# A change to a kernel

A Trainium2 kernel in raw Bass. Each change is traced through the code before it is run; then its result is given, and at the end why.

## The inputs

From the reference program:

~~~python
kernel_name = 'mk_rec_standalone_d1_rec_r8_21c91a'
~~~

The reference program's inputs, by name, type and shape:

~~~text
r_dense: float32 [512, 13]
r_sparse_idx: int32 [512, 26]
L0_rec_emb_tables: float32 [26, 12500, 64]
L0_rec_dw1: float32 [13, 64]
L0_rec_db1: float32 [64]
L0_rec_dw2: float32 [64, 64]
L0_rec_db2: float32 [64]
L0_rec_ow1: float32 [2079, 512]
L0_rec_ob1: float32 [512]
L0_rec_ow2: float32 [512, 256]
L0_rec_ob2: float32 [256]
L0_rec_ow3: float32 [256, 128]
L0_rec_ob3: float32 [128]
L0_rec_ow4: float32 [128, 1]
L0_rec_ob4: float32 [1]
~~~

## The kernel

This version passes the check below.

~~~python
from contextlib import ExitStack
import concourse.bass as bass
from concourse import mybir
B = 512
NF = 26
V = 12500
D = 64
ND = 13
NE = NF + 1
H1, H2, H3 = 512, 256, 128
P = 128
TILES = B // P
FIELD_CHUNKS = NF // 2
QUAD = 32
SLOTS = 7
QUAD_SLOTS = [6, 6, 7, 7]
PLACES = 4 * SLOTS
DENSE_PLACE = SLOTS - 1
IDLE_PLACE = 2 * SLOTS - 1
SPARSE_PLACES = [SLOTS * q + s for q in range(4) for s in range(QUAD_SLOTS[q])]
ONES_ROW = PLACES
CHUNKS = FIELD_CHUNKS + SLOTS
W_FIRST = 4
W_GROUP = 2
W_GROUPS = CHUNKS // W_GROUP
W_RING = 5
FREE_AT = {0: 4, 8: 8, 16: 12, 24: 13}
HALF = P // 2
GRPS = HALF // 4
AHEAD = 5
LAG = 3
LEFT = range(FIELD_CHUNKS - LAG, FIELD_CHUNKS)
FIRST, LAST = 0, TILES - 1
DENSE_X, DENSE_W1, DENSE_W2, DENSE_B1, DENSE_B2 = 0, B, B + D, B + 2 * D, B + 2 * D + 1
DENSE_COLS = B + 2 * D + 2
IDENT, OW2, OW3 = 0, P, P + 4 * H2
OW4 = OW3 + 2 * H3
OB2, OB3, OB4 = OW4 + 1, OW4 + 3, OW4 + 4
SMALL_COLS = OW4 + 5
F32 = mybir.dt.float32
F32R = mybir.dt.float32r
I32 = mybir.dt.int32
ACT = mybir.ActivationFunctionType
ALU = mybir.AluOpType
def build(nc, idx, tables, dense_pack, small_pack, w1, out):
    with ExitStack() as ctx:
        def sb(name, shape, dt=F32):
            return ctx.enter_context(nc.sbuf_tensor(name, shape, dt))
        def ps(name, shape):
            return ctx.enter_context(nc.psum_tensor(name, shape, F32))
        def sem(name):
            return ctx.enter_context(nc.semaphore(name))
        idx_raw = sb("idx_raw", [P, TILES, NF], I32)
        idx_wrap = sb("idx_wrap", [P, TILES, NF], I32)
        idx_pos = sb("idx_pos", [P, TILES, NF], I32)
        idx_lim = sb("idx_lim", [P, TILES, NF], I32)
        table_base = sb("table_base", [P, TILES, NF], I32)
        rows = sb("rows", [P, TILES, NF], I32)
        tile_rows = sb("tile_rows", [P, 2, NF], I32)
        gathered = sb("gathered", [P, NF, D])
        dense_sb = sb("dense_sb", [D, DENSE_COLS])
        small = sb("small", [P, SMALL_COLS])
        dense_h = sb("dense_h", [D, B])
        dense_emb = sb("dense_emb", [D, B])
        w_raw = sb("w_raw", [P, W_RING, W_GROUP, H1])
        w_hi = sb("w_hi", [P, CHUNKS, H1], F32R)
        w_lo = sb("w_lo", [P, CHUNKS, H1], F32R)
        emb = sb("emb", [P, PLACES, P])
        x_hi = sb("x_hi", [P, FIELD_CHUNKS, P], F32R)
        x_lo = sb("x_lo", [P, FIELD_CHUNKS, P], F32R)
        pairs = sb("pairs", [P, SLOTS, P])
        p_hi = sb("p_hi", [P, SLOTS, P], F32R)
        p_lo = sb("p_lo", [P, SLOTS, P], F32R)
        z1 = sb("z1", [P, H1])
        z1t = sb("z1t", [P, H1 // P, P])
        z2t = sb("z2t", [P, H2 // P, P])
        z3t = sb("z3t", [P, P])
        y = sb("y", [1, B])
        ident = small[:, IDENT:IDENT + P]
        ow2 = small[:, OW2:OW2 + 4 * H2].rearrange("p (k n) -> p k n", k=4)
        ow3 = small[:, OW3:OW3 + 2 * H3].rearrange("p (k n) -> p k n", k=2)
        ow4 = small[:, OW4:OW4 + 1]
        turned = [ps(f"turned{i}", [P, 512]) for i in range(2)]
        acc = ps("acc", [P, H1])
        inter = [ps(f"inter{i}", [P, 512]) for i in range(2)]
        bank_a, bank_b = (ps(f"bank_{x}", [P, 512]) for x in "ab")
        dense_mm1, dense_mm2 = bank_a[0:D, :], bank_b[0:D, :]
        z1_turned = [bank_a[:, 0:2 * P], bank_b[:, 0:2 * P]]
        z2_ps = [bank_a[:, 0:P], bank_b[:, 0:P]]
        z3_ps = bank_a[:, 0:P]
        y_ps = bank_b[0:1, 0:P]
        idx_in = sem("idx_in")
        base_made = sem("base_made")
        idx_step = sem("idx_step")
        rows_ready = sem("rows_ready")
        rows_done = sem("rows_done")
        dense_in = sem("dense_in")
        small_in = sem("small_in")
        w_in = [sem(f"w_in{i}") for i in range(W_RING)]
        w_hi_done = sem("w_hi_done")
        w_lo_done = sem("w_lo_done")
        dense_mm = sem("dense_mm")
        dense_act = sem("dense_act")
        ones_set = sem("ones_set")
        chunk_in = [sem(f"chunk_in{c}") for c in range(FIELD_CHUNKS)]
        chunk_free = sem("chunk_free")
        hi_done = sem("hi_done")
        raw_done = sem("raw_done")
        pool_went_on = sem("pool_went_on")
        pe_went_on = sem("pe_went_on")
        lo_done = sem("lo_done")
        dense_placed = sem("dense_placed")
        inter_done = sem("inter_done")
        moved_act = sem("moved_act")
        moved_dve = sem("moved_dve")
        p_hi_done = sem("p_hi_done")
        p_lo_done = sem("p_lo_done")
        acc_done = sem("acc_done")
        z1_done = sem("z1_done")
        z1_turn = sem("z1_turn")
        z1t_done = sem("z1t_done")
        z2_mm = sem("z2_mm")
        z2_act = sem("z2_act")
        z2_dve = sem("z2_dve")
        z3_mm = sem("z3_mm")
        z3_act = sem("z3_act")
        y_mm = sem("y_mm")
        y_done = sem("y_done")
        y_out = sem("y_out")
        block = ctx.enter_context(nc.Block())
        SPLIT_SLOTS = [(0, 2), (2, 4), (4, SLOTS)]
        PARTS = len(SPLIT_SLOTS)
        def place(s):
            return SPARSE_PLACES[s]
        def move(copy, k, quads):
            for j in quads:
                for q in range(4):
                    top = QUAD_SLOTS[q]
                    src = inter[k][QUAD * j:QUAD * j + PLACES, 0:GRPS * PLACES] \
                        .rearrange("p (n g) -> p n g", g=PLACES)[:, :, SLOTS * q:SLOTS * q + top]
                    dst = pairs[QUAD * q:QUAD * q + PLACES, 0:top, HALF * k:HALF * (k + 1)] \
                        .rearrange("p s (n j) -> p n s j", j=4)[:, :, :, j]
                    last = copy(dst, src)
            return last
        @block.sync
        def _(sp):
            sp.dma_start(idx_raw[:], idx).then_inc(idx_in, 16)
            for g in range(W_GROUPS):
                if g >= W_RING:
                    sp.wait_ge(w_lo_done, g - W_RING + 1)
                sp.dma_start(w_raw[:, g % W_RING], w1[:, g * W_GROUP:(g + 1) * W_GROUP, :]) \
                  .then_inc(w_in[g % W_RING], 16)
            sp.wait_ge(y_done, TILES)
            sp.dma_start(out, y[:]).then_inc(y_out, 16)
            sp.wait_ge(y_out, 16)
        @block.gpsimd
        def _(pool):
            nc.gpsimd.iota(table_base[:], pattern=[[0, TILES], [V, NF]], base=0,
                           channel_multiplier=0).then_inc(base_made, 1)
            with pool.Fori(0, TILES // 2) as pair:
                for half in range(2):
                    t = pair * 2 + half
                    pool.wait_ge(rows_ready, t + 1)
                    for s in range(NF):
                        c = s // 2
                        if s in FREE_AT:
                            pool.wait_ge(chunk_free, t * FIELD_CHUNKS + FREE_AT[s])
                            pool.sem_inc(pool_went_on, 1)
                        pool.indirect_dma_start(
                            out=gathered[:, s, :], out_offset=None, in_=tables,
                            in_offset=bass.IndirectOffsetOnAxis(ap=tile_rows[:, half, s:s + 1], axis=0),
                        ).then_inc(chunk_in[c], 16)
        @block.tensor
        def _(pe):
            pe.sem_inc(chunk_free, FIELD_CHUNKS)
            pe.wait_ge(dense_in, 16)
            nc.tensor.matmul(dense_mm1, dense_sb[0:ND, DENSE_W1:DENSE_W1 + D],
                             dense_sb[0:ND, DENSE_X:DENSE_X + B], start=True, stop=True).then_inc(dense_mm, 1)
            pe.wait_ge(dense_act, 1)
            nc.tensor.matmul(dense_mm2, dense_sb[:, DENSE_W2:DENSE_W2 + D],
                             dense_h[:], start=True, stop=True).then_inc(dense_mm, 1)
            pe.wait_ge(small_in, 16)
            def product(hi, lo, chunk, first=False, last=False):
                nc.tensor.matmul(acc[:], hi, w_hi[:, chunk, :], start=first, stop=False)
                nc.tensor.matmul(acc[:], hi, w_lo[:, chunk, :], start=False, stop=False)
                return nc.tensor.matmul(acc[:], lo, w_hi[:, chunk, :], start=False, stop=last)
            def turn(t, c):
                pe.wait_ge(chunk_in[c], t * 32 + 32)
                if c >= 2:
                    pe.wait_ge(raw_done, t * NF + 2 * (c - 1))
                nc.tensor.transpose(turned[c % 2][:, 0:P], gathered[:, 2 * c:2 * c + 2, :]
                                    .rearrange("p f d -> p (f d)"), ident).then_inc(chunk_free, 1)
            def field_product(t, c):
                if c not in LEFT:
                    pe.wait_ge(lo_done, t * FIELD_CHUNKS + c + 1)
                product(x_hi[:, c, :], x_lo[:, c, :], c, first=(c == 0))
            def interactions(t):
                pe.wait_ge(raw_done, (t + 1) * NF)
                pe.wait_ge(dense_placed, t + 1)
                pe.sem_inc(pe_went_on, 1)
                for b in range(P):
                    k, j, n = b // HALF, b % 4, b % HALF // 4
                    mm = nc.tensor.matmul(inter[k][QUAD * j:QUAD * j + PLACES, n * PLACES:(n + 1) * PLACES],
                                          emb[0:D, :, b], emb[0:D, :, b], start=True, stop=True)
                    if b % HALF == HALF - 1:
                        mm.then_inc(inter_done, 1)
                        if k == 0:
                            pe.wait_ge(lo_done, (t + 1) * FIELD_CHUNKS)
                        for c in [LEFT[:1], LEFT[1:]][k]:
                            field_product(t, c)
            def pair_product(t, part):
                pe.wait_ge(p_lo_done, t * PARTS + part + 1)
                for s in range(*SPLIT_SLOTS[part]):
                    mm = product(p_hi[:, s, :], p_lo[:, s, :], FIELD_CHUNKS + s, last=(s == SLOTS - 1))
                if part == PARTS - 1:
                    mm.then_inc(acc_done, 1)
            def z1_to_features(t):
                for k in range(H1 // P):
                    if k % 2 == 0:
                        pe.wait_ge(z1_done, t * 2 + k // 2 + 1)
                    mm = nc.tensor.transpose(z1_turned[k // 2][:, k % 2 * P:(k % 2 + 1) * P],
                                             z1[:, k * P:(k + 1) * P], ident)
                    if k % 2:
                        mm.then_inc(z1_turn, 1)
            def layer2(t):
                for m in range(H2 // P):
                    for k in range(H1 // P):
                        if m == 0 and k % 2 == 0:
                            pe.wait_ge(z1t_done, t * 2 + k // 2 + 1)
                        mm = nc.tensor.matmul(z2_ps[m], ow2[:, k, m * P:(m + 1) * P],
                                              z1t[:, k, :], start=(k == 0), stop=(k == H1 // P - 1))
                    mm.then_inc(z2_mm, 1)
            def layer3(t):
                pe.wait_ge(z2_act, t + 1)
                nc.tensor.matmul(z3_ps, ow3[:, 0, :], z2t[:, 0, :], start=True, stop=False)
                pe.wait_ge(z2_dve, t + 1)
                nc.tensor.matmul(z3_ps, ow3[:, 1, :], z2t[:, 1, :], start=False, stop=True) \
                  .then_inc(z3_mm, 1)
            def layer4(t):
                pe.wait_ge(z3_act, t + 1)
                nc.tensor.matmul(y_ps, ow4, z3t[:], start=True, stop=True).then_inc(y_mm, 1)
            for c in range(AHEAD):
                turn(0, c)
            for c in range(AHEAD):
                pe.wait_ge(w_lo_done, c // W_GROUP + 1)
                field_product(0, c)
            pe.wait_ge(w_lo_done, W_GROUPS)
            with pe.Fori(0, LAST) as t:
                for c in range(AHEAD, FIELD_CHUNKS):
                    turn(t, c)
                    if AHEAD <= c - LAG:
                        field_product(t, c - LAG)
                interactions(t)
                turn(t + 1, 0)
                turn(t + 1, 1)
                pair_product(t, 0)
                turn(t + 1, 2)
                pair_product(t, 1)
                turn(t + 1, 3)
                pair_product(t, 2)
                z1_to_features(t)
                field_product(t + 1, 0)
                turn(t + 1, 4)
                field_product(t + 1, 1)
                layer2(t)
                field_product(t + 1, 2)
                layer3(t)
                field_product(t + 1, 3)
                layer4(t)
                field_product(t + 1, 4)
            for c in range(AHEAD, FIELD_CHUNKS):
                turn(LAST, c)
                if AHEAD <= c - LAG:
                    field_product(LAST, c - LAG)
            interactions(LAST)
            for part in range(PARTS):
                pair_product(LAST, part)
            z1_to_features(LAST)
            layer2(LAST)
            layer3(LAST)
            layer4(LAST)
        @block.scalar
        def _(act):
            act.dma_start(dense_sb[:], dense_pack).then_inc(dense_in, 16)
            act.dma_start(small[:], small_pack).then_inc(small_in, 16)
            act.wait_ge(dense_mm, 1)
            nc.scalar.activation(dense_h[:], dense_mm1, ACT.Relu,
                                 bias=dense_sb[:, DENSE_B1:DENSE_B1 + 1]).then_inc(dense_act, 1)
            act.wait_ge(dense_mm, 2)
            nc.scalar.activation(dense_emb[:], dense_mm2, ACT.Relu,
                                 bias=dense_sb[:, DENSE_B2:DENSE_B2 + 1]).then_inc(dense_act, 1)
            def weights_hi(g):
                act.wait_ge(w_in[g % W_RING], 16 * (g // W_RING + 1))
                nc.scalar.activation(w_hi[:, g * W_GROUP:(g + 1) * W_GROUP, :], w_raw[:, g % W_RING],
                                     ACT.Copy).then_inc(w_hi_done, 1)
            for g in range(W_FIRST):
                weights_hi(g)
            act.wait_ge(small_in, 16)
            def raw(t, c):
                bank = turned[c % 2]
                act.wait_ge(chunk_free, t * FIELD_CHUNKS + FIELD_CHUNKS + c + 1)
                nc.scalar.activation(emb[:, place(2 * c), :], bank[:, 0:P], ACT.Copy).then_inc(raw_done, 1)
                nc.scalar.activation(emb[0:D, place(2 * c + 1), :], bank[D:P, 0:P], ACT.Copy) \
                  .then_inc(raw_done, 1)
            def moves(t):
                for k in range(2):
                    act.wait_ge(inter_done, t * 2 + k + 1)
                    move(lambda dst, src: nc.scalar.activation(dst, src, ACT.Copy), k, (0, 1)) \
                        .then_inc(moved_act, 1)
                act.wait_ge(moved_act, t * 2 + 2)
                act.wait_ge(moved_dve, t * 2 + 2)
            def pairs_hi(part):
                part = slice(*SPLIT_SLOTS[part])
                nc.scalar.activation(p_hi[:, part, :], pairs[:, part, :], ACT.Copy).then_inc(p_hi_done, 1)
            def z1_relu(t):
                act.wait_ge(acc_done, t + 1)
                for k in range(2):
                    half = slice(k * H1 // 2, (k + 1) * H1 // 2)
                    nc.scalar.activation(z1[:, half], acc[:, half], ACT.Relu).then_inc(z1_done, 1)
            def z2_z3_relu(t):
                act.wait_ge(z2_mm, t * 2 + 1)
                nc.scalar.activation(z2t[:, 0, :], z2_ps[0], ACT.Relu,
                                     bias=small[:, OB2:OB2 + 1]).then_inc(z2_act, 1)
                act.wait_ge(z3_mm, t + 1)
                nc.scalar.activation(z3t[:], z3_ps, ACT.Relu,
                                     bias=small[:, OB3:OB3 + 1]).then_inc(z3_act, 1)
            for c in range(AHEAD):
                raw(0, c)
            for g in range(W_FIRST, W_GROUPS):
                weights_hi(g)
            with act.Fori(0, LAST) as t:
                for c in range(AHEAD, FIELD_CHUNKS):
                    raw(t, c)
                moves(t)
                for part in range(PARTS):
                    pairs_hi(part)
                for c in range(3):
                    raw(t + 1, c)
                z1_relu(t)
                for c in range(3, AHEAD):
                    raw(t + 1, c)
                z2_z3_relu(t)
            for c in range(AHEAD, FIELD_CHUNKS):
                raw(LAST, c)
            moves(LAST)
            for part in range(PARTS):
                pairs_hi(part)
            z1_relu(LAST)
            z2_z3_relu(LAST)
        @block.vector
        def _(dve):
            dve.wait_ge(idx_in, 16)
            def row_numbers(n, tiles, to, done):
                nc.vector.tensor_scalar(idx_wrap[:, tiles, :], idx_raw[:, tiles, :], 0, V, ALU.is_lt, ALU.mult) \
                  .then_inc(idx_step, 1)
                dve.wait_ge(idx_step, n + 1)
                nc.vector.tensor_tensor(idx_pos[:, tiles, :], idx_raw[:, tiles, :], idx_wrap[:, tiles, :],
                                        ALU.add).then_inc(idx_step, 1)
                dve.wait_ge(idx_step, n + 2)
                nc.vector.tensor_scalar(idx_lim[:, tiles, :], idx_pos[:, tiles, :], 0, V - 1, ALU.max, ALU.min) \
                  .then_inc(idx_step, 1)
                dve.wait_ge(idx_step, n + 3)
                dve.wait_ge(base_made, 1)
                nc.vector.tensor_tensor(to, idx_lim[:, tiles, :], table_base[:, tiles, :], ALU.add) \
                  .then_inc(done, 1)
            row_numbers(0, slice(0, 1), tile_rows[:, 0:1, :], rows_ready)
            row_numbers(3, slice(1, TILES), rows[:, 1:TILES, :], rows_done)
            nc.vector.memset(pairs[:], 1.0).then_inc(ones_set, 1)
            nc.vector.memset(emb[:, IDLE_PLACE, :], 0.0).then_inc(ones_set, 1)
            def weights_lo(g):
                dve.wait_ge(w_hi_done, g + 1)
                part = slice(g * W_GROUP, (g + 1) * W_GROUP)
                nc.vector.tensor_tensor(w_lo[:, part, :], w_raw[:, g % W_RING], w_hi[:, part, :],
                                        ALU.subtract).then_inc(w_lo_done, 1)
            for g in range(W_FIRST):
                weights_lo(g)
            dve.wait_ge(dense_act, 2)
            dve.wait_ge(ones_set, 2)
            dve.wait_ge(small_in, 16)
            def dense_place(t):
                tile = bass.ds(t * P, P)
                if t is not FIRST:
                    dve.wait_ge(p_lo_done, t * PARTS)
                nc.vector.tensor_copy(emb[0:D, DENSE_PLACE, :], dense_emb[:, tile])
                nc.vector.tensor_copy(pairs[0:D, SLOTS - 1, :], dense_emb[:, tile]).then_inc(dense_placed, 1)
            def split(t, c):
                x = emb[:, place(2 * c), :]
                dve.wait_ge(raw_done, t * NF + 2 * c + 1)
                nc.vector.tensor_copy(x_hi[:, c, :], x).then_inc(hi_done, 1)
                dve.wait_ge(hi_done, t * FIELD_CHUNKS + c + 1)
                nc.vector.tensor_tensor(x_lo[:, c, :], x, x_hi[:, c, :], ALU.subtract).then_inc(lo_done, 1)
            def moves(t):
                for k in range(2):
                    dve.wait_ge(inter_done, t * 2 + k + 1)
                    move(nc.vector.tensor_copy, k, (2, 3)).then_inc(moved_dve, 1)
            def pairs_lo(t, part):
                dve.wait_ge(p_hi_done, t * PARTS + part + 1)
                part = slice(*SPLIT_SLOTS[part])
                nc.vector.tensor_tensor(p_lo[:, part, :], pairs[:, part, :], p_hi[:, part, :],
                                        ALU.subtract).then_inc(p_lo_done, 1)
            def z1_features(t):
                for k in range(2):
                    dve.wait_ge(z1_turn, t * 2 + k + 1)
                    nc.vector.tensor_copy(z1t[:, 2 * k:2 * k + 2, :],
                                          z1_turned[k].rearrange("p (k b) -> p k b", k=2)).then_inc(z1t_done, 1)
            def z2_and_y(t):
                dve.wait_ge(z2_mm, t * 2 + 2)
                nc.vector.tensor_scalar(z2t[:, 1, :], z2_ps[1], small[:, OB2 + 1:OB2 + 2], 0.0,
                                        ALU.add, ALU.max).then_inc(z2_dve, 1)
                dve.wait_ge(y_mm, t + 1)
                nc.vector.tensor_scalar(y[:, bass.ds(t * P, P)], y_ps, small[0:1, OB4:OB4 + 1], None,
                                        ALU.add).then_inc(y_done, 1)
            dense_place(FIRST)
            for c in range(AHEAD):
                split(0, c)
            for g in range(W_FIRST, W_GROUPS):
                weights_lo(g)
            dve.wait_ge(rows_done, 1)
            with dve.Fori(0, LAST) as t:
                nc.vector.tensor_copy(tile_rows[:, bass.ds((t + 1) % 2, 1), :], rows[:, bass.ds(t + 1, 1), :]) \
                  .then_inc(rows_ready, 1)
                for c in range(AHEAD, FIELD_CHUNKS):
                    split(t, c)
                moves(t)
                for part in range(PARTS):
                    pairs_lo(t, part)
                dense_place(t + 1)
                for c in range(3):
                    split(t + 1, c)
                z1_features(t)
                for c in range(3, AHEAD):
                    split(t + 1, c)
                z2_and_y(t)
            for c in range(AHEAD, FIELD_CHUNKS):
                split(LAST, c)
            moves(LAST)
            for part in range(PARTS):
                pairs_lo(LAST, part)
            z1_features(LAST)
            z2_and_y(LAST)
def lay_out(inputs):
    import numpy as np
    def given(name):
        return np.asarray(inputs[name])
    ow1 = given("L0_rec_ow1")
    w1 = np.zeros((P, CHUNKS, H1), ow1.dtype)
    fields = ow1[D:NE * D].reshape(FIELD_CHUNKS, P, H1)
    w1[:, 0:FIELD_CHUNKS] = fields.transpose(1, 0, 2)
    places = [DENSE_PLACE, *SPARSE_PLACES]
    for g in range(1, NE):
        q, slot = divmod(places[g], SLOTS)
        for f in range(g):
            pair = NE * D + f * NE - f * (f + 1) // 2 + g - f - 1
            w1[QUAD * q + places[f], FIELD_CHUNKS + slot] = ow1[pair]
    w1[0:D, CHUNKS - 1] = ow1[0:D]
    w1[ONES_ROW, FIELD_CHUNKS] = given("L0_rec_ob1")
    dense_pack = np.zeros((D, DENSE_COLS), ow1.dtype)
    dense_pack[0:ND, DENSE_X:DENSE_X + B] = given("r_dense").T
    dense_pack[0:ND, DENSE_W1:DENSE_W1 + D] = given("L0_rec_dw1")
    dense_pack[:, DENSE_W2:DENSE_W2 + D] = given("L0_rec_dw2")
    dense_pack[:, DENSE_B1] = given("L0_rec_db1")
    dense_pack[:, DENSE_B2] = given("L0_rec_db2")
    small = np.zeros((P, SMALL_COLS), ow1.dtype)
    small[:, IDENT:IDENT + P] = np.eye(P, dtype=ow1.dtype)
    small[:, OW2:OW2 + 4 * H2] = given("L0_rec_ow2").reshape(4, P, H2).transpose(1, 0, 2).reshape(P, -1)
    small[:, OW3:OW3 + 2 * H3] = given("L0_rec_ow3").reshape(2, P, H3).transpose(1, 0, 2).reshape(P, -1)
    small[:, OW4:OW4 + 1] = given("L0_rec_ow4")
    small[:, OB2:OB2 + 2] = given("L0_rec_ob2").reshape(2, P).T
    small[:, OB3] = given("L0_rec_ob3")
    small[0, OB4] = given("L0_rec_ob4")[0]
    idx = given("r_sparse_idx").reshape(TILES, P, NF).transpose(1, 0, 2)
    return {
        "idx": np.ascontiguousarray(idx),
        "tables": given("L0_rec_emb_tables").reshape(NF * V, D),
        "dense_pack": dense_pack,
        "small_pack": small,
        "w1": w1,
    }
def kernel(**inputs):
    import concourse.bacc as bacc
    from concourse.bass_utils import run_bass_kernel_spmd
    nc = bacc.Bacc("TRN2", target_bir_lowering=False, num_devices=1)
    arrays = lay_out(inputs)
    args = [nc.dram_tensor(name, a.shape, mybir.dt.from_np(a.dtype), kind="ExternalInput").ap()
            for name, a in arrays.items()]
    out = nc.dram_tensor("out", (1, B), F32, kind="ExternalOutput").ap()
    build(nc, *args, out)
    got = run_bass_kernel_spmd(nc, [arrays], core_ids=[0])
    return got.results[0]["out"].reshape(B, 1)
~~~

## The check

Each version is built for the chip and then run in the instruction-level simulator with its race detector on. The run must end, and the outputs must be finite and agree with the reference within bounds. A version can fail by a data race, a semaphore race, a deadlock, NaN or inf, wrong values, a read of memory that it has not written, or a refusal by the build. The simulator fills memory that was never written with NaN and refuses most reads of bytes that still belong to an earlier tile.

## Change 1, to the kernel above

~~~diff
--- before.py
+++ after.py
@@ -28,8 +28,7 @@
 HALF = P // 2
 GRPS = HALF // 4
 AHEAD = 5
-LAG = 3
-LEFT = range(FIELD_CHUNKS - LAG, FIELD_CHUNKS)
+LAG = 2
 FIRST, LAST = 0, TILES - 1
 DENSE_X, DENSE_W1, DENSE_W2, DENSE_B1, DENSE_B2 = 0, B, B + D, B + 2 * D, B + 2 * D + 1
 DENSE_COLS = B + 2 * D + 2
@@ -83,12 +82,12 @@
         turned = [ps(f"turned{i}", [P, 512]) for i in range(2)]
         acc = ps("acc", [P, H1])
         inter = [ps(f"inter{i}", [P, 512]) for i in range(2)]
-        bank_a, bank_b = (ps(f"bank_{x}", [P, 512]) for x in "ab")
+        bank_a, bank_b, bank_c = (ps(f"bank_{x}", [P, 512]) for x in "abc")
         dense_mm1, dense_mm2 = bank_a[0:D, :], bank_b[0:D, :]
         z1_turned = [bank_a[:, 0:2 * P], bank_b[:, 0:2 * P]]
         z2_ps = [bank_a[:, 0:P], bank_b[:, 0:P]]
-        z3_ps = bank_a[:, 0:P]
-        y_ps = bank_b[0:1, 0:P]
+        z3_ps = bank_c[:, 0:P]
+        y_ps = bank_c[0:1, P:2 * P]
         idx_in = sem("idx_in")
         base_made = sem("base_made")
         idx_step = sem("idx_step")
@@ -191,8 +190,7 @@
                 nc.tensor.transpose(turned[c % 2][:, 0:P], gathered[:, 2 * c:2 * c + 2, :]
                                     .rearrange("p f d -> p (f d)"), ident).then_inc(chunk_free, 1)
             def field_product(t, c):
-                if c not in LEFT:
-                    pe.wait_ge(lo_done, t * FIELD_CHUNKS + c + 1)
+                pe.wait_ge(lo_done, t * FIELD_CHUNKS + c + 1)
                 product(x_hi[:, c, :], x_lo[:, c, :], c, first=(c == 0))
             def interactions(t):
                 pe.wait_ge(raw_done, (t + 1) * NF)
@@ -204,10 +202,6 @@
                                           emb[0:D, :, b], emb[0:D, :, b], start=True, stop=True)
                     if b % HALF == HALF - 1:
                         mm.then_inc(inter_done, 1)
-                        if k == 0:
-                            pe.wait_ge(lo_done, (t + 1) * FIELD_CHUNKS)
-                        for c in [LEFT[:1], LEFT[1:]][k]:
-                            field_product(t, c)
             def pair_product(t, part):
                 pe.wait_ge(p_lo_done, t * PARTS + part + 1)
                 for s in range(*SPLIT_SLOTS[part]):
@@ -245,38 +239,42 @@
                 pe.wait_ge(w_lo_done, c // W_GROUP + 1)
                 field_product(0, c)
             pe.wait_ge(w_lo_done, W_GROUPS)
-            with pe.Fori(0, LAST) as t:
+            def tile(t, first=False, last=False):
                 for c in range(AHEAD, FIELD_CHUNKS):
                     turn(t, c)
-                    if AHEAD <= c - LAG:
+                    if c - LAG >= AHEAD:
                         field_product(t, c - LAG)
+                for c in range(FIELD_CHUNKS - LAG, FIELD_CHUNKS - 1):
+                    field_product(t, c)
                 interactions(t)
-                turn(t + 1, 0)
-                turn(t + 1, 1)
-                pair_product(t, 0)
-                turn(t + 1, 2)
-                pair_product(t, 1)
-                turn(t + 1, 3)
-                pair_product(t, 2)
+                field_product(t, FIELD_CHUNKS - 1)
+                if not first:
+                    layer2(t - 1)
+                for part in range(PARTS):
+                    if not last:
+                        turn(t + 1, part)
+                    pair_product(t, part)
+                if not last:
+                    turn(t + 1, PARTS)
+                if not first:
+                    layer3(t - 1)
                 z1_to_features(t)
-                field_product(t + 1, 0)
-                turn(t + 1, 4)
-                field_product(t + 1, 1)
-                layer2(t)
-                field_product(t + 1, 2)
-                layer3(t)
-                field_product(t + 1, 3)
-                layer4(t)
-                field_product(t + 1, 4)
-            for c in range(AHEAD, FIELD_CHUNKS):
-                turn(LAST, c)
-                if AHEAD <= c - LAG:
-                    field_product(LAST, c - LAG)
-            interactions(LAST)
-            for part in range(PARTS):
-                pair_product(LAST, part)
-            z1_to_features(LAST)
+                if not last:
+                    field_product(t + 1, 0)
+                    for c in range(PARTS + 1, AHEAD):
+                        turn(t + 1, c)
+                    field_product(t + 1, 1)
+                if not first:
+                    layer4(t - 1)
+                if not last:
+                    for c in range(2, AHEAD):
+                        field_product(t + 1, c)
+            tile(FIRST, first=True)
+            with pe.Fori(FIRST + 1, LAST) as t:
+                tile(t)
+            tile(LAST, last=True)
             layer2(LAST)
+            pe.wait_ge(y_done, LAST)
             layer3(LAST)
             layer4(LAST)
         @block.scalar
@@ -317,36 +315,41 @@
                 for k in range(2):
                     half = slice(k * H1 // 2, (k + 1) * H1 // 2)
                     nc.scalar.activation(z1[:, half], acc[:, half], ACT.Relu).then_inc(z1_done, 1)
-            def z2_z3_relu(t):
+            def z2_relu(t):
                 act.wait_ge(z2_mm, t * 2 + 1)
                 nc.scalar.activation(z2t[:, 0, :], z2_ps[0], ACT.Relu,
                                      bias=small[:, OB2:OB2 + 1]).then_inc(z2_act, 1)
+            def z3_relu(t):
                 act.wait_ge(z3_mm, t + 1)
                 nc.scalar.activation(z3t[:], z3_ps, ACT.Relu,
                                      bias=small[:, OB3:OB3 + 1]).then_inc(z3_act, 1)
-            for c in range(AHEAD):
-                raw(0, c)
-            for g in range(W_FIRST, W_GROUPS):
-                weights_hi(g)
-            with act.Fori(0, LAST) as t:
+            def tile(t, first=False, last=False):
                 for c in range(AHEAD, FIELD_CHUNKS):
                     raw(t, c)
                 moves(t)
                 for part in range(PARTS):
                     pairs_hi(part)
-                for c in range(3):
-                    raw(t + 1, c)
+                if not first:
+                    z2_relu(t - 1)
+                if not last:
+                    for c in range(PARTS):
+                        raw(t + 1, c)
                 z1_relu(t)
-                for c in range(3, AHEAD):
-                    raw(t + 1, c)
-                z2_z3_relu(t)
-            for c in range(AHEAD, FIELD_CHUNKS):
-                raw(LAST, c)
-            moves(LAST)
-            for part in range(PARTS):
-                pairs_hi(part)
-            z1_relu(LAST)
-            z2_z3_relu(LAST)
+                if not first:
+                    z3_relu(t - 1)
+                if not last:
+                    for c in range(PARTS, AHEAD):
+                        raw(t + 1, c)
+            for c in range(AHEAD):
+                raw(0, c)
+            for g in range(W_FIRST, W_GROUPS):
+                weights_hi(g)
+            tile(FIRST, first=True)
+            with act.Fori(FIRST + 1, LAST) as t:
+                tile(t)
+            tile(LAST, last=True)
+            z2_relu(LAST)
+            z3_relu(LAST)
         @block.vector
         def _(dve):
             dve.wait_ge(idx_in, 16)
@@ -403,41 +406,51 @@
                     dve.wait_ge(z1_turn, t * 2 + k + 1)
                     nc.vector.tensor_copy(z1t[:, 2 * k:2 * k + 2, :],
                                           z1_turned[k].rearrange("p (k b) -> p k b", k=2)).then_inc(z1t_done, 1)
-            def z2_and_y(t):
+            def z2_relu(t):
                 dve.wait_ge(z2_mm, t * 2 + 2)
                 nc.vector.tensor_scalar(z2t[:, 1, :], z2_ps[1], small[:, OB2 + 1:OB2 + 2], 0.0,
                                         ALU.add, ALU.max).then_inc(z2_dve, 1)
+            def outputs(t):
                 dve.wait_ge(y_mm, t + 1)
                 nc.vector.tensor_scalar(y[:, bass.ds(t * P, P)], y_ps, small[0:1, OB4:OB4 + 1], None,
                                         ALU.add).then_inc(y_done, 1)
+            def next_rows(t):
+                nc.vector.tensor_copy(tile_rows[:, bass.ds((t + 1) % 2, 1), :], rows[:, bass.ds(t + 1, 1), :]) \
+                  .then_inc(rows_ready, 1)
+            def tile(t, first=False, last=False):
+                if not last:
+                    next_rows(t)
+                for c in range(AHEAD, FIELD_CHUNKS):
+                    split(t, c)
+                moves(t)
+                for part in range(PARTS):
+                    pairs_lo(t, part)
+                if not first:
+                    z2_relu(t - 1)
+                if not last:
+                    dense_place(t + 1)
+                    for c in range(PARTS):
+                        split(t + 1, c)
+                z1_features(t)
+                if not last:
+                    split(t + 1, PARTS)
+                if not first:
+                    outputs(t - 1)
+                if not last:
+                    for c in range(PARTS + 1, AHEAD):
+                        split(t + 1, c)
             dense_place(FIRST)
             for c in range(AHEAD):
                 split(0, c)
             for g in range(W_FIRST, W_GROUPS):
                 weights_lo(g)
             dve.wait_ge(rows_done, 1)
-            with dve.Fori(0, LAST) as t:
-                nc.vector.tensor_copy(tile_rows[:, bass.ds((t + 1) % 2, 1), :], rows[:, bass.ds(t + 1, 1), :]) \
-                  .then_inc(rows_ready, 1)
-                for c in range(AHEAD, FIELD_CHUNKS):
-                    split(t, c)
-                moves(t)
-                for part in range(PARTS):
-                    pairs_lo(t, part)
-                dense_place(t + 1)
-                for c in range(3):
-                    split(t + 1, c)
-                z1_features(t)
-                for c in range(3, AHEAD):
-                    split(t + 1, c)
-                z2_and_y(t)
-            for c in range(AHEAD, FIELD_CHUNKS):
-                split(LAST, c)
-            moves(LAST)
-            for part in range(PARTS):
-                pairs_lo(LAST, part)
-            z1_features(LAST)
-            z2_and_y(LAST)
+            tile(FIRST, first=True)
+            with dve.Fori(FIRST + 1, LAST) as t:
+                tile(t)
+            tile(LAST, last=True)
+            z2_relu(LAST)
+            outputs(LAST)
 def lay_out(inputs):
     import numpy as np
     def given(name):
~~~

### Trace

1. Hunks in order.
- `LAG` 3→2, `LEFT` removed: PE placement of `field_product`, `lo_done`.
- `bank_c` added; `z3_ps` becomes `bank_c[:, 0:P]`, `y_ps` becomes `bank_c[0:1, P:2P]`.
- `field_product` always waits `lo_done >= 13t+c+1`.
- `interactions` loses the `lo_done` wait and its field products.
- PE `tile`: layers 2–4 run one tile late; `pe.wait_ge(y_done, LAST)` added; touches `bank_a`, `bank_b`, `bank_c`, `z1t`, `z2t`, `z3t`, `acc`.
- ACT: `z2_z3_relu` split in two, each called with `t - 1`.
- DVE: `z2_and_y` split into `z2_relu` and `outputs`, called with `t - 1`; `split(t+1, 3)` and `split(t+1, 4)` are separated.

2. PSUM space: `turned` 2, `acc` 1, `inter` 2, `bank_a/b/c` 3. Each is [128, 512] fp32, 2048 bytes per partition: 8 × 2048 = 16384 bytes, exactly the 8 banks stated by the Trainium skill, "PSUM — Partial Sum Buffer". It fits.

3. Counts. Tiles are 0 (first), 1 and 2 (loop), 3 (last). Products per tile: 0–4 earlier, c=7..12 give 5..10, `range(11, 12)` gives 11, then 12. All 13 are present, with `first=(c == 0)` issued after `z1_to_features(t)` waited `z1_done >= 2t+2`, so `acc` has been read. Turns for t+1 are 0,1,2,3,4 in order; `raw` and `split` also keep order 0..4, so the counts of `chunk_free`, `raw_done` and `lo_done` keep their meaning. Layers 2–4 run for tiles 0,1,2 in tiles 1,2,3, then for `LAST`.

4. Program order in a middle tile t.
- PE: interactions, fp(t,12), layer2(t-1), turn0, pp0, turn1, pp1, turn2, pp2, turn3, layer3(t-1), z1_to_features(t), fp(t+1,0), turn4, fp1, layer4(t-1), fp2–4.
- ACT: raw 5–12, moves, pairs_hi ×3, z2_relu(t-1), raw(t+1,0..2), z1_relu(t), z3_relu(t-1), raw 3, raw 4.
- DVE: split 5–12, moves, pairs_lo ×3, z2_relu(t-1), dense_place, split 0–2, z1_features, split 3, outputs(t-1), split 4.

5. Can the waits form a cycle? With t=1: turn(2,2) needs `raw_done >= 52+2`, raw(2,0), which follows pairs_hi and z2_relu(0) (`z2_mm >= 1`, layer2(0) already issued). turn(2,3) needs 56, raw(2,1), after turn1. layer3(0) needs `z2_act >= 1` and `z2_dve >= 1`, both reachable after pairs_lo. z1_relu(1) follows raw(2,2) and `acc_done >= 2`, both issued earlier on PE. turn(2,4) needs 58, raw(2,2). fp(2,0), fp(2,1) need splits 0 and 1, which come before z1_features. layer4(0) needs z3_relu(0), after z1_relu. fp(2,3) needs split 3, after z1_features and raw 3. fp(2,4) needs split 4, after outputs(0) (`y_mm >= 1`). Pool: chunks 0–4 of tile t+1 need `chunk_free >= 13(t+1)+8`, reached at turn(t,7) with the initial 13, and `rows_ready` from the head of the DVE tile. Every wait is fed from an earlier point.

6. `emb` against `split(t,12)`, since the `lo_done` wait left `interactions`. Both only read `emb`. raw(t+1,0) overwrites `place(0)` after `moves` waited `inter_done`. `x_hi[:, c]` rewritten by split(t+1,c) follows raw(t+1,c), behind turn(t+1,c), later on PE than fp(t,c). Matmuls complete in program order according to the Trainium skill, "TensorE: Matmul & The Clock Gate", and the increment sits on the transpose, so this is ordered.

7. `bank_a`/`bank_b`. layer2(t-1) writes them after its waits on `z1t_done >= 2(t-1)+1, +2`. The m=0, k=0 matmul writes `bank_a` after `z1t_done >= 2t-1`, the copy out of `bank_a`; m=1 comes after the second wait. z1_to_features(t) overwrites them after layer3(t-1) waited `z2_act >= t` and `z2_dve >= t`. In tile 0 the dense reads precede z1_relu(0) on ACT, and `z1_done` is awaited. Tail: layer2(3) waits `z1t_done >= 7, 8`. All closed.

8. `z1t`, `z2t`, `z3t`. z1_features(t) waits `z1_turn`, later on PE than layer2(t-1). z2_relu(t-1) waits `z2_mm` from layer2(t-1), later than layer3(t-2). Tail: z2_relu(3) waits on layer2(3), after layer3(2). z3_relu(t-1) waits `z3_mm` from layer3(t-1), after layer4(t-2). Ordered through PE completion order.

9. `bank_c`, now shared by `z3_ps` (columns 0–127) and `y_ps` (partition 0, columns 128–255, quadrant 0). Any overlap of two engines in this bank matters, whatever the columns.
- layer4(t-1) write against ACT's read of `z3_ps`: `pe.wait_ge(z3_act, t)` closes it.
- DVE read of `y_ps` against that ACT read: DVE waits `y_mm`, which follows `z3_act`.
- layer3(t-1) in tile t against outputs(t-2) in DVE tile t-1: for t=2, outputs(0) precedes split(2,4) on DVE, and PE's fp(2,4) waits `lo_done >= 31` at the end of tile 1. The page on PSUM calls the VectorE queue strict FIFO; later still, layer3(1) waits `z2_dve >= 2`, many DVE instructions on. The original relies on `y_ps` only through later waits, and here `lo_done` comes from a later instruction of the same engine.
- ACT z3_relu(t-2) read against layer3(t-1): layer4(t-2) waited `z3_act`.
- Tail: outputs(2) runs in DVE tile 3; `pe.wait_ge(y_done, LAST)` = 3 is its increment, before layer3(3). Also covers layer4(3).
- `start=True` in layer4 clears bits in quadrant 0 only after the z3 group has ended; layer3's two matmuls have no other `bank_c` write between them.

10. `turned` banks. turn(t+1,3) writes `turned[1]` after raw(t+1,1); turn4 writes `turned[0]` after raw 2. turn(t+1,0) writes `turned[0]`, read by raw(t,12), and `interactions` waited `raw_done >= 26(t+1)`. turn(t,5) needs raw(t,3), at the end of the ACT tile before. Closed.

11. `pairs`, `p_hi`, `inter`. `dense_place(t+1)` keeps `p_lo_done >= 3(t+1)`, and follows `moves(t)` for `emb`. ACT moves(t+1) follow `inter_done`, behind `dense_placed`. `p_hi` rewrite follows moves, behind pair_product(t) on PE. `inter` overwrite follows pp waits of the tile before. `z1` rewrite waits `acc_done`, later than z1_to_features(t-1). These chains survive.

12. `tile_rows` in next_rows(t) overwrites half (t+1)%2, used by tile t-1's gathers. It follows split(t,4), which comes long after turn(t-1,0) to turn(t-1,12) had between them waited on all `chunk_in`. For t=0 half 1 is unwritten before, after `rows_done`.

13. Build questions. `dense_place(t + 1)` is called with 1, not `FIRST`, so the wait stays. `bass.ds((t - 1) * P, P)` and waits such as `(t-1)*2+1` now use a register minus one, and loops start at 1; values stay non-negative (t=1 gives 0). `bass.ds` with Python integers already occurs for `LAST`. The Trainium skill does not say how such loop expressions lower. More distinct expressions per loop could strain registers, which the printed lines cannot settle.

14. Weighing. No cycle, no count mismatch and no unwritten read was found. The riskiest new access is layer3's write to `bank_c` against the DVE read in `outputs`; it is closed in the loop by the `lo_done` wait in `field_product(t + 1, 4)` and in the tail by `pe.wait_ge(y_done, LAST)`. Remaining risks are a build refusal and a race report on that bank. The forecast is a pass.

Verdict before the run: it passes the check (chance of passing: 77 in 100).

### Result

The version passed the check.

## Why change 1 passed

A near version failed with a data race:

~~~text
PsumBankConflict: PSUM bank conflict (core 0): PE WRITE(bank_c) and the earlier DVE READ(bank_c) both use PSUM bank 7, partitions 0-31, and nothing orders them: the earlier instruction is DVE instruction #225 and engine PE is only synchronized with DVE instructions through #224.
[cut]
~~~

From that version to this one:

~~~diff
--- before.py
+++ after.py
@@ -275,4 +275,5 @@
             tile(LAST, last=True)
             layer2(LAST)
+            pe.wait_ge(y_done, LAST)
             layer3(LAST)
             layer4(LAST)
~~~

The rule comes from the message and from the Trainium skill, "PSUM — Partial Sum Buffer", which agree: two engines must be ordered per bank and 32-partition quadrant, even on disjoint columns. The change puts `z3_ps = bank_c[:, 0:P]` and `y_ps = bank_c[0:1, P:2 * P]` in one bank, and both have partitions in the quadrant 0-31 (`y_ps` is partition 0 alone).

The weak place is the tail. The first matmul of `layer3(LAST)` writes `bank_c` after `pe.wait_ge(z2_act, t + 1)` alone; the `z2_dve` wait stands before the second matmul. The latest VectorE work that PE has waited for is `z1t_done >= 8` in `layer2(LAST)`. In the last DVE tile the splits after `z1_features(3)` are skipped, so `outputs(2)`, which reads `y_ps`, comes directly after it. That fits the message: counted from 1 in issue order, the VectorE compute instructions number 32 before the tiles, 50 in tile 0, 52 in each of tiles 1 and 2, and 38 in tile 3 up to the second `z1_features(3)` copy. That copy is #224 and `outputs(2)` is #225, so the write is that first matmul.

`pe.wait_ge(y_done, LAST)` waits for 3, the increment of `outputs(2)`, and is the one line the near version lacks. Earlier tiles need no such line: `outputs(t - 1)` precedes `split(t + 1, 4)`, which PE's `field_product(t + 1, 4)` awaits (`lo_done >= 31` for t = 1, 44 for t = 2) before the next `layer3`. On the chip: not run.

The trace in hindsight. Step 9 decided it: it saw that `z3_ps` and `y_ps` share quadrant 0 of `bank_c` and tied the tail to `pe.wait_ge(y_done, LAST)` = 3, the line whose absence gives the near version's conflict. Its added remark, "layer3(1) waits `z2_dve >= 2`", gives no cover to the first matmul, which is issued before that wait; the `lo_done >= 31` wait carries that case. Step 13 left the lowering of `t - 1` expressions and register use open; the build accepted both. The doubt in step 14 about a race report on `bank_c` is settled for the simulator only.

To carry over. When a change moves two PSUM views into one bank and peels a last tile that skips work, check for each PE write in the tail which wait orders it after the other engine's last read of that bank and quadrant. A wait placed between two matmuls of a group does not cover the first one.
